# A change to a kernel

A Trainium2 kernel in raw Bass. Each change is traced through the code before it is run; then its result is given, and at the end why.

## The inputs

From the reference program:

~~~python
kernel_name = 'mk_cond_resid_d2_seqx_r2_0c5fbf'
~~~

The reference program's inputs, by name, type and shape:

~~~text
x: float32 [32, 128, 2048]
itok_B_0_7: int32 [32]
itok_B_2182_4065: int32 [32]
itok_B_78_3631: int32 [32]
_lenS: int32 [32]
L0_cond_W_sess: float32 [8, 128, 256]
L0_cond_b_sess: float32 [8, 256]
L0_cond_W2: float32 [256, 128]
L0_cond_b2: float32 [128]
L1_cond_log_dt: float32 [128]
L1_cond_C: float32 [128, 64, 2]
L1_cond_log_A_real: float32 [128, 64]
L1_cond_A_imag: float32 [128, 64]
L1_cond_D: float32 [128]
~~~

## The kernel

This version passes the check below. Parts that the changes do not touch are left out, as marked.

~~~python
import math
from contextlib import ExitStack
import concourse.bass as bass
from concourse import mybir
F32 = mybir.dt.float32
BF16 = mybir.dt.bfloat16
I32 = mybir.dt.int32
ACT = mybir.ActivationFunctionType
ALU = mybir.AluOpType
P = 128
B, CH, L = 32, 128, 2048
HID, SESS, MODES = 256, 8, 64
T = 128
SUP = 2 * T
NSUP = L // SUP
BLK = 512
NBLK = L // BLK
NPAR = 6
F, RHO, ALPHA, BETA, GAIN_D, GAIN_O = range(NPAR)
KPAD = 3 * T
LOG2E = math.log2(math.e)
LN2_HI = 0.693359375
LN2_LO = math.log(2.0) - LN2_HI
POWERS = (1.0, 16.0, float(SUP))
NPOW = len(POWERS)
ROUND = 1.5 * 2.0 ** 23
TWO_PI = 6.283185
def session_and_state_space_layer(nc, x, sid, seq_len, out_len, chan_count, w_sess, b_sess, w2, b2,
                                  log_dt, c_in, log_a, a_imag, d_in, out):
    ctx = ExitStack()
    with ctx:
        def sb(name, shape, dt=F32):
            return ctx.enter_context(nc.sbuf_tensor(name, shape, dt))
        def sem(name):
            return ctx.enter_context(nc.semaphore(name))
        def pair(name, shape, dt=F32, n=2):
            return [sb(f"{name}{i}", shape, dt) for i in range(n)]
        mid_dram = nc.dram_tensor("mid_scratch", [NSUP // 2, B, CH, 2 * SUP], F32, kind="Internal").ap()
        kpad_dram = nc.dram_tensor("kernel_scratch", [CH, 2, KPAD], BF16, kind="Internal").ap()
# ... lines 40 to 94 left out
        SLOTS, GH = 4, 2
# ... lines 96 to 118 left out
        bank = [ctx.enter_context(nc.psum_tensor(f"bank{i}", [P, 512], F32)) for i in range(8)]
# ... lines 120 to 190 left out
        def wait(eng, s, value):
            if not isinstance(value, int) or value > 0:
                eng.wait_ge(s, value)
        def peeled(eng, count, body):
            body(0, True, False)
            with eng.Fori(1, count - 1) as i:
                body(i, False, False)
            body(count - 1, False, True)
        def pair_row(table, j, n, outer):
            v = table[:, :, bass.ds(j * GH, GH)].rearrange("p r g -> p g r")
            return v.unsqueeze(3).to_broadcast([P, GH, 16, n]) if outer else v.unsqueeze(2).to_broadcast([P, GH, n, 16])
        def w_count(b, s):
            return (b - s) * (16 // BPI) + 16
        def x_table(link, eng, rows, cols, tmp, s=None):
            n = rows.stop - rows.start
            row = lambda p: par_t[:, p, cols].unsqueeze(1).to_broadcast([P, n, cols.stop - cols.start])
            link(eng.tensor_tensor(tmp[0][:, 0:n, cols], l_re[:, rows, cols], row(ALPHA), ALU.mult), False)
            link(eng.tensor_tensor(tmp[1][:, 0:n, cols], l_im[:, rows, cols], row(BETA), ALU.mult))
            link(eng.tensor_tensor(x1[:, rows, cols], tmp[0][:, 0:n, cols], tmp[1][:, 0:n, cols], ALU.add), True, s)
        BPI = 2
        NI1 = B // BPI
        XCH = 3 * CH // 4
        AHEAD = 3
        HPI = SLOTS * GH
        NI2 = CH // HPI
        PPI = SLOTS
        KA = 1024 // SUP
        @block.sync
        def _(sp):
# ... lines 220 to 239 left out
            HALF = L // 2
            def load_block(b, s, q):
                cols = slice(q * BLK, (q + 1) * BLK)
                sp.dma_start(x_in[s][:, cols], x[bass.ds(b, 1), :, cols].rearrange("a c t -> (a c) t")
                             ).then_inc(x_loaded[s][q], 16)
            def load_weights(b, s):
                session = sp.value_load(sid_row[0:1, bass.ds(b, 1)], min_val=0, max_val=SESS - 1)
                sp.dma_start(w_raw[s][:, :], w_sess[bass.ds(session, 1), :, :].rearrange("a c h -> (a c) h")
                             ).then_inc(w_loaded[s], 16)
# ... lines 249 to 252 left out
            def store_kernel():
                sp.wait_ge(consts, 1)
                sp.dma_start(kpad_dram[:, :, 0:T - 1], zeros[:, :, 0:T - 1]).then_inc(kpad_out, 16)
                sp.wait_ge(kernel_ready, 1)
                for g in range(4):
                    for half in range(2):
                        sp.dma_start(bass.AP(tensor=kpad_dram.tensor, offset=(g * 32 * 2 + half) * KPAD + T - 1,
                                              ap=[[16, 16], [2 * KPAD, 32], [1, 16]]),
                                      taps_half[32 * g:32 * g + 16, half, :, :]).then_inc(kpad_out, 16)
# ... lines 262 to 285 left out
            def load_group(g, s):
                src = bass.AP(tensor=mid_dram.tensor, offset=0,
                              ap=[[CH * 2 * SUP, P], [2 * SUP, CH], [1, 2 * SUP]])
                sp.dma_start(xt[s][:, :, :, :].rearrange("p g a t -> p g (a t)"),
                             src[:, bass.ds(g * GH, GH), :]).then_inc(xt_loaded[s], 16)
                src = bass.AP(tensor=kpad_dram.tensor, offset=0, ap=[[1, P], [KPAD, 2 * CH], [1, SUP]])
                sp.dma_start(toep[s][:, :, :, :].rearrange("p g c t -> p (g c) t"),
                             src[:, bass.ds(g * 2 * GH, 2 * GH), :]).then_inc(toep_loaded[s], 16)
            for s in range(SLOTS):
                load_group(s, s)
            def store_pairs(i, first, last):
                for q in range(PPI):
                    j = i * PPI + q
                    sp.wait_ge(o_ready, GH * j + GH)
                    for k in range(KA):
                        c0 = k * 2 * SUP
                        sp.dma_start(out[:, bass.ds(GH * j, GH), c0:c0 + 2 * SUP],
                                     o_sb[q % 2][k * B:(k + 1) * B, :, :, :].rearrange("b g a t -> b g (a t)")
                                     ).then_inc(o_stored[q % 2], 16)
                    if not last:
                        load_group((i + 1) * SLOTS + q, q)
# ... lines 307 to 312 left out
            def link(ins, waits=True, s=None):
                steps[0] += 1
                ins.then_inc(pool_step, 1)
                if waits:
                    pool.wait_ge(pool_step, steps[0])
# ... lines 318 to 354 left out
            def low_half(i, u):
                n, s, q = i * BPI * NBLK + u, u // NBLK % BPI, u % NBLK
                pool.wait_ge(x_high, n + 1)
                pool.tensor_tensor(x_lo[:, q, :], x_in[s][:, q * BLK:(q + 1) * BLK], x_hi[:, q, :],
                                   ALU.subtract).then_inc(x_low, 1)
            def add_x(i, u):
                n, s, q = i * BPI * NBLK + u, u // NBLK % BPI, u % NBLK
                cols = slice(q * BLK, (q + 1) * BLK)
                pool.wait_ge(mid_masked, n + 1)
                if q % 2 == 0:
                    wait(pool, mid_stored[s][q // 2], 16 * i)
                pool.tensor_tensor(
                    mid_out[s][:, cols].rearrange("p (c t) -> p c t", t=T)[:, :, T - 1::-1],
                    mid_m[u % 2][:, :].rearrange("p (c t) -> p c t", t=T),
                    x_in[s][:, cols].rearrange("p (c t) -> p c t", t=T), ALU.add).then_inc(mid_added, 1)
            for u in range(AHEAD):
                low_half(0, u)
            def blocks_pool(i, first, last):
                for u in range(BPI * NBLK):
                    if not (last and u >= BPI * NBLK - AHEAD):
                        low_half(i, u + AHEAD)
                    if not (first and u < 2):
                        add_x(i - 1 if u < 2 else i, (u - 2) % (BPI * NBLK))
            peeled(pool, NI1, blocks_pool)
            for u in (-2, -1):
                add_x(NI1 - 1, BPI * NBLK + u)
            def powers(j, q):
                wait(pool, e_low, j - 1)
                wait(pool, e_ready, j)
                pool.tensor_tensor(etmp[0][:, :, :, :], pair_row(l_re, j, 16, True), pair_row(z1, j, 16, False),
                                   ALU.mult).then_inc(e_step, 1)
                pool.tensor_tensor(etmp[1][:, :, :, :], pair_row(l_im, j, 16, True), pair_row(z2, j, 16, False),
                                   ALU.mult).then_inc(e_step, 1)
                pool.wait_ge(e_step, 2 * j + 2)
                pool.tensor_tensor(e32[q % 2][:, :, :, :], etmp[0][:, :, :, :], etmp[1][:, :, :, :],
                                   ALU.add).then_inc(e_ready, 1)
            def state_low(j, q):
                pool.wait_ge(s_high, j + 1)
                pool.tensor_tensor(s_lo[q % 2][:, :, :], s32[q % 2][:, :, :], s_hi[q % 2][:, :, :],
                                   ALU.subtract).then_inc(s_low, 1)
            def add_input(h, u):
                s, g = u // GH, u % GH
                pool.wait_ge(y_masked, h + 1)
                if g == 0:
                    wait(pool, o_stored[s % 2], (h - u % (2 * GH)) // (2 * GH) * (16 * KA) if isinstance(h, int)
                         else (h - u % (2 * GH)) * (16 * KA // (2 * GH)))
                pool.tensor_tensor(
                    o_sb[s % 2][:, g, :, :].rearrange("p a (c t) -> p a c t", t=T),
                    y_m[u % 2].rearrange("p a (c t) -> p a c t", t=T),
                    xt[s][:, g, :, :].rearrange("p a (c t) -> p a c t", t=T)[:, :, :, T - 1::-1],
                    ALU.add).then_inc(o_ready, 1)
            pool.wait_ge(tables_ready, 1)
            powers(0, 0)
            powers(1, 1)
            def pairs_pool(i, first, last):
                for q in range(PPI):
                    j = i * PPI + q
                    start = first and q == 0
                    if not start:
                        state_low(j - 1, q + 1)
                    if not (last and q >= PPI - 2):
                        powers(j + 2, (q + 2) % PPI)
                    if not start:
                        for g in range(GH):
                            add_input(GH * (j - 1) + g, (GH * (q - 1) + g) % HPI)
            peeled(pool, NI2, pairs_pool)
            state_low(CH // GH - 1, PPI - 1)
            for g in range(GH):
                add_input(CH - GH + g, HPI - GH + g)
        @block.scalar
        def _(act):
            act.wait_ge(waves_in, 1)
            act.activation(hv[4][:, :], hv[2][:, :], ACT.Sin, scale=TWO_PI).then_inc(waves, 1)
            act.activation(hv[5][:, :], hv[2][:, :], ACT.Sin, scale=TWO_PI / 2).then_inc(waves, 1)
            act.activation(hv[6][:, :], par[:, RHO, 0, :], ACT.Tanh, scale=-0.5).then_inc(waves, 1)
            act.wait_ge(waves_in, 2)
            act.activation(seed[:, :, :], seed[:, :, :], ACT.Tanh, scale=-0.5).then_inc(waves, 1)
            act.wait_ge(waves_in, 4)
            act.activation(seed_im[:, :, :], seed_im[:, :, :], ACT.Sin, scale=TWO_PI).then_inc(waves, 1)
            act.activation(seed_re[:, :, :], seed_re[:, :, :], ACT.Sin, scale=TWO_PI).then_inc(waves, 1)
            def weights_high(b, s):
                act.wait_ge(w_loaded[s], w_count(b, s))
                act.wait_ge(col_ready, b + 1)
                wait(act, hid_ready, 2 * NBLK * (b - 1))
                act.activation(w_hi[s][:, :], w_raw[s][:, :], ACT.Copy, scale=batch_col[s][:, 0:1]).then_inc(w_high, 1)
            weights_high(0, 0)
            def copy_taps(g):
                act.wait_ge(pe_setup, 4)
                rows = slice(32 * g, 32 * g + 16)
                act.activation(taps[rows, :, :], bank[7][rows, :].rearrange("p (h r) -> p h r", r=16), ACT.Copy
                               ).then_inc(taps_copied, 1)
            def gelus(i, first, last):
                for u in range(BPI * NBLK):
                    n = i * BPI * NBLK + u
                    wait(act, g_low, n - 1)
                    for h in range(2):
                        act.wait_ge(hid_ready, 2 * n + h + 1)
                        act.activation(g32[:, u % 2, h, :], hid_ps[u % 2][h][:, :], ACT.Gelu,
                                       bias=batch_col[u // NBLK][:, 2 + h:3 + h]
                                       ).then_inc(gelu_done, 1)
                    act.wait_ge(gelu_done, 2 * n + 2)
                    wait(act, mid_ready, n - 3)
                    act.activation(g_hi[u % 4][:, :, :], g32[:, u % 2, :, :], ACT.Copy).then_inc(g_high, 1)
                    if u % NBLK == 1 and not (last and u > NBLK):
                        weights_high(i * BPI + u // NBLK + 1, (u // NBLK + 1) % BPI)
                    if first and u >= NBLK:
                        copy_taps(u - NBLK)
            peeled(act, NI1, gelus)
            def high(dst, src, s):
                act.activation(dst, src, ACT.Copy).then_inc(s, 1)
            def state_high(j, q):
                act.wait_ge(state_ready, 4 * j + 4)
                wait(act, y_done, GH * (j - 1))
                high(s_hi[q % 2][:, :, :], s32[q % 2][:, :, :], s_high)
            def input_high(h, u):
                act.wait_ge(u_turned, h + 1)
                wait(act, y_local, h - 3)
                high(u_hi[u % 4][:, :, :], up_ps[:, :].rearrange("p (c k) -> p c k", c=2), u_high)
            def matrix_high(j):
                act.wait_ge(b_made, j + 1)
                wait(act, v_done, j)
                high(b_hi[:, :, :], bt_ps[:, :].rearrange("p (g c) -> p g c", g=GH), b_high)
            def powers_high(j, q):
                act.wait_ge(e_ready, j + 1)
                wait(act, y_done, GH * (j - 3))
                high(e_hi[q % 4][:, :, :], e32[q % 2][:, :, :, :].rearrange("p g a b -> p g (a b)"), e_high)
            def diagonals(dst, k, q, s):
                for g in range(GH):
                    act.activation(dst[:, g, :], ident[:, :], ACT.Copy, scale=cols[q % 2][:, k, g:g + 1]).then_inc(s, 1)
            def gain_diagonals(j, q):
                act.wait_ge(cols_ready, j + 1)
                wait(act, gain_low, j)
                diagonals(gain, 0, q, gain_diag)
            def gains_high(j, q):
                act.wait_ge(gain_ready, GH * j + GH)
                wait(act, b_made, j - 1)
                high(gain_hi[q % 2][:, :, :], gain[:, :, :], gain_high)
            def step_diagonals(j, q, k):
                if k == 2:
                    wait(act, state_added, 4 * (j - 1))
                    act.wait_ge(cols_ready, j + 1)
                diagonals((r_sb if k == 2 else r2_sb)[q % 2], k, q, r_diag)
            def halves(i, first, last):
                for q in range(PPI):
                    j = i * PPI + q
                    end, end2 = last and q == PPI - 1, last and q >= PPI - 2
                    if not end:
                        gains_high(j + 1, q + 1)
                        input_high(GH * (j + 1), GH * (q + 1))
                        step_diagonals(j + 1, q + 1, 2)
                        matrix_high(j + 1)
                        input_high(GH * (j + 1) + 1, GH * (q + 1) + 1)
                        step_diagonals(j + 1, q + 1, 4)
                    state_high(j, q)
                    if not end2:
                        gain_diagonals(j + 2, q + 2)
                        powers_high(j + 2, q + 2)
            gain_diagonals(0, 0)
            powers_high(0, 0)
            gains_high(0, 0)
            for k in (2, 4):
                step_diagonals(0, 0, k)
            matrix_high(0)
            for g in range(GH):
                input_high(g, g)
            gain_diagonals(1, 1)
            powers_high(1, 1)
            peeled(act, NI2, halves)
        @block.vector
        def _(dve):
            done = {}
            def link(ins, waits=True, s=None):
                s = s or dve_step
                done[s.name] = done.get(s.name, 0) + 1
                ins.then_inc(s, 1)
                if waits:
                    dve.wait_ge(s, done[s.name])
            def ts(o, i, a, op0, b=None, op1=ALU.bypass, waits=True, s=None):
                if b is None:
                    link(dve.tensor_scalar(o, i, a, None, op0), waits, s)
                else:
                    link(dve.tensor_scalar(o, i, a, b, op0, op1), waits, s)
            def tt(o, a, b, op, waits=True, s=None):
                link(dve.tensor_tensor(o, a, b, op), waits, s)
            def stt(o, a, c, op0, b, op1, waits=True, s=None):
                link(dve.scalar_tensor_tensor(o, a, c, b, op0, op1), waits, s)
            def copy(o, i, waits=True, s=None):
                link(dve.tensor_copy(o, i), waits, s)
            dve.wait_ge(modes_in, 16 * 4)
            n_, r_, q_, y_ = (e[:, :] for e in ex)
            ts(n_, expin[:, :], LOG2E, ALU.mult, ROUND, ALU.add)
            ts(n_, n_, ROUND, ALU.subtract)
            ts(n_, n_, -126.0, ALU.max, 127.0, ALU.min)
            stt(r_, n_, -LN2_HI, ALU.mult, expin[:, :], ALU.add)
            stt(r_, n_, -LN2_LO, ALU.mult, r_, ALU.add)
            ts(ex_i[:, :], n_, 127.0, ALU.add, 2.0 ** 23, ALU.mult, waits=False)
            ts(q_, r_, 1.0 / 5040, ALU.mult)
            for k in (720, 120, 24, 6, 2, 1):
                stt(q_, q_, 1.0 / k, ALU.add, r_, ALU.mult)
            stt(y_, q_, 1.0, ALU.add, ex_i[:, :].bitcast(F32), ALU.mult)
            ar, dt = ex[3][:, 0:MODES], ex[3][:, MODES:MODES + 1]
            h_ = [m[:, :] for m in hv]
            for a in range(2):
                ts(par[:, F, a, :], aim[:, :], dt, ALU.mult, 1.0 / (2 * math.pi), ALU.mult, waits=False)
                ts(par[:, RHO, a, :], ar, dt, ALU.mult, s=to_pe if a == 1 else None)
            f = par[:, F, 0, :]
            ts(h_[3], f, ROUND, ALU.add)
            ts(h_[3], h_[3], ROUND, ALU.subtract)
            tt(h_[2], f, h_[3], ALU.subtract, s=waves_in)
            dve.wait_ge(params_in, 16 * (6 + 4 + KA))
            dve.wait_ge(consts, 1)
            copy(onehot[:, :], sid8[:, :], waits=False)
            copy(ccf[:, :], cc_i[:, :], waits=False)
            copy(batch_t[:, :, 1], len_i[:, :], waits=False)
            copy(w2hi[:, :, :], w2_raw[:, :, :], waits=False)
            copy(blend_t[:, 0, 0:1], olen_i[:, :])
            ts(onehot[:, :], onehot[:, :], part[0:SESS, :], ALU.is_equal, s=to_pe)
            ts(batch_t[:, :, 0], ccf[:, :], part[:, :], ALU.is_gt, waits=False)
            tt(w2lo[:, :, :], w2_raw[:, :, :], w2hi[:, :, :], ALU.subtract, waits=False)
            ts(thr[:, :], thr[:, :], blend_t[:, 0, 0:1], ALU.add)
            for a in range(2):
                ts(omask[:, a, :], time_row[:, 0:SUP], thr[:, a:a + 1], ALU.is_lt, waits=False)
            dve.wait_ge(pe_setup, 1)
            copy(par_t[:, 0:2, :], bank[5][:, 0:2 * CH].rearrange("p (c h) -> p c h", c=2))
            turns, whole = (m[:, :, :] for m in seed_t)
            for k, r in enumerate(POWERS):
                ts(seed[:, k, :], par_t[:, RHO, :], r, ALU.mult, waits=False)
                ts(turns[:, k, :], par_t[:, F, :], r, ALU.mult, waits=k == NPOW - 1)
            dve.drain().then_inc(waves_in, 1)
            for dst in (seed_im, seed_re):
                ts(whole, turns, ROUND, ALU.add)
                ts(whole, whole, ROUND, ALU.subtract)
                tt(dst[:, :, :], turns, whole, ALU.subtract, s=waves_in)
                if dst is seed_im:
                    ts(turns, turns, 0.25, ALU.add)
            tt(h_[7], ar, ar, ALU.mult, waits=False)
            tt(h_[8], aim[:, :], aim[:, :], ALU.mult)
            tt(h_[7], h_[7], h_[8], ALU.add)
            link(dve.reciprocal(h_[7], h_[7]))
            dve.wait_ge(waves, 4)
            ts(whole, seed[:, :, :], -1.0, ALU.mult, 1.0, ALU.add)
            link(dve.reciprocal(whole, whole))
            stt(seed[:, :, :], seed[:, :, :], 1.0, ALU.add, whole, ALU.mult)
            dve.wait_ge(waves, 6)
            tt(seed_im[:, :, :], seed_im[:, :, :], seed[:, :, :], ALU.mult, waits=False)
            tt(seed_re[:, :, :], seed_re[:, :, :], seed[:, :, :], ALU.mult)
            dve.drain().then_inc(seeds_ready, 1)
            stt(h_[5], h_[5], -2.0, ALU.mult, h_[5], ALU.mult, waits=False)
            ts(h_[8], h_[6], -1.0, ALU.mult, 1.0, ALU.add)
            link(dve.reciprocal(h_[8], h_[8]))
            stt(h_[6], h_[6], 2.0, ALU.mult, h_[8], ALU.mult)
            stt(h_[9], h_[6], 1.0, ALU.add, h_[4], ALU.mult, waits=False)
            stt(h_[8], h_[5], 1.0, ALU.add, h_[6], ALU.mult)
            tt(h_[8], h_[8], h_[5], ALU.add)
            tt(h_[0], h_[8], ar, ALU.mult, waits=False)
            tt(h_[1], h_[9], aim[:, :], ALU.mult, waits=False)
            tt(h_[2], h_[8], aim[:, :], ALU.mult, waits=False)
            tt(h_[3], h_[9], ar, ALU.mult)
            tt(h_[10], h_[1], h_[0], ALU.subtract, waits=False)
            stt(h_[11], h_[2], -1.0, ALU.mult, h_[3], ALU.subtract)
            tt(h_[10], h_[10], h_[7], ALU.mult, waits=False)
            tt(h_[11], h_[11], h_[7], ALU.mult)
            cr, ci = cc2[:, :, 0], cc2[:, :, 1]
            tt(h_[0], h_[10], cr, ALU.mult, waits=False)
            tt(h_[1], h_[11], ci, ALU.mult, waits=False)
            tt(h_[4], h_[11], cr, ALU.mult, waits=False)
            tt(h_[5], h_[10], ci, ALU.mult)
            ts(h_[8], h_[8], 1.0, ALU.add, waits=False)
            tt(h_[2], h_[0], h_[1], ALU.subtract, waits=False)
            tt(h_[3], h_[4], h_[5], ALU.add)
            tt(h_[0], h_[2], h_[8], ALU.mult, waits=False)
            tt(h_[1], h_[3], h_[9], ALU.mult, waits=False)
            tt(h_[4], h_[2], h_[9], ALU.mult, waits=False)
            tt(h_[5], h_[3], h_[8], ALU.mult)
            tt(h_[6], h_[0], h_[1], ALU.subtract, waits=False)
            tt(h_[7], h_[4], h_[5], ALU.add)
            for k, a, row, factor in ((ALPHA, 0, 2, 2.0), (ALPHA, 1, 3, -2.0), (BETA, 0, 3, -2.0), (BETA, 1, 2, -2.0),
                                      (GAIN_D, 0, 6, 2.0), (GAIN_D, 1, 6, -2.0), (GAIN_O, 0, 7, -2.0), (GAIN_O, 1, 7, -2.0)):
                ts(par[:, k, a, :], h_[row], factor, ALU.mult, waits=False)
            dve.drain().then_inc(to_pe, 1)
            sq_re, sq_im = (e32[k][:, :, :, :].rearrange("p g a b -> p (g a b)").rearrange("p (k h) -> p k h", h=CH)
                            for k in range(2))
            tmp = [m[:, :].rearrange("p (r h) -> p r h", h=CH) for m in mid_out]
            copy(sq_re[:, 0, :], seed_re[:, 0, :], waits=False)
            copy(sq_im[:, 0, :], seed_im[:, 0, :])
            def squared(re_out, im_out, re, im):
                tt(tmp[0][:, 0, :], re, re, ALU.mult, waits=False)
                tt(tmp[1][:, 0, :], im, im, ALU.mult, waits=False)
                stt(im_out, re, 2.0, ALU.mult, im, ALU.mult)
                tt(re_out, tmp[0][:, 0, :], tmp[1][:, 0, :], ALU.subtract)
            for k in range(3):
                squared(sq_re[:, k + 1, :], sq_im[:, k + 1, :], sq_re[:, k, :], sq_im[:, k, :])
            top, low = slice(0, MODES), slice(MODES, P)
            for z, one, none in ((z1, top, low), (z2, low, top)):
                link(dve.memset(z[one, 0, :], 1.0), False)
                link(dve.memset(z[none, 0, :], 0.0))
            for k in range(4):
                n = 1 << k
                re_n = sq_re[:, k, :].unsqueeze(1).to_broadcast([P, n, CH])
                im_n = sq_im[:, k, :].unsqueeze(1).to_broadcast([P, n, CH])
                old, new = slice(0, n), slice(n, 2 * n)
                for dst, a, b, op in ((z1, z1, z2, ALU.add), (z2, z2, z1, ALU.subtract)):
                    tt(tmp[0][:, old, :], a[:, old, :], re_n, ALU.mult, waits=False)
                    tt(tmp[1][:, old, :], b[:, old, :], im_n, ALU.mult)
                    tt(dst[:, new, :], tmp[0][:, old, :], tmp[1][:, old, :], op)
            dve.wait_ge(pe_setup, 2)
            copy(batch_t[:, :, 2:4], bank[7][:, 0:2 * B].rearrange("p (c b) -> p b c", c=2), waits=False)
            dve.wait_ge(pe_setup, 3)
            copy(par_t[:, 2:NPAR, :], bank[6][:, :].rearrange("p (c h) -> p c h", c=4), s=par_ready)
            copy(blend_t[:, 0:2, :], par_t[:, GAIN_D:GAIN_O + 1, :], waits=False)
            copy(blend_t[:, 2, :], seed_re[:, 2, :], waits=False)
            squared(blend_t[:, 4, :], blend_t[:, 5, :], seed_re[:, 2, :], seed_im[:, 2, :])
            ts(blend_t[:, 3, :], seed_im[:, 2, :], sgn[:, :], ALU.mult, waits=False)
            ts(blend_t[:, 5, :], blend_t[:, 5, :], sgn[:, :], ALU.mult)
            dve.wait_ge(l_ready, 1)
            x_table(link, dve, slice(0, 16), slice(0, XCH), tmp, to_pe)
            def kernel_taps(g):
                dve.wait_ge(taps_copied, g + 1)
                one = slice(32 * g, 32 * g + 1)
                tt(taps[one, :, 0], taps[one, :, 0], d_rows[one, :], ALU.add)
                if g == 3:
                    link(dve.tensor_copy(taps_half[:, 0, :, :], taps[:, :, :]))
                    tt(taps_half[:, 1, :, :], taps[:, :, :], taps_half[:, 0, :, :], ALU.subtract, s=kernel_ready)
                    dve.drain().then_inc(tables_ready, 1)
            def batch_columns(b, s):
                wait(dve, mask_ready, NBLK * (b - 1))
                dve.tensor_copy(batch_col[s][:, :], batch_t[:, bass.ds(b, 1), :].rearrange("p a c -> p (a c)")
                                ).then_inc(col_ready, 1)
            def weights_low(b, s):
                dve.wait_ge(w_high, b + 1)
                dve.scalar_tensor_tensor(w_lo[s][:, :], w_raw[s][:, :], batch_col[s][:, 0:1], w_hi[s][:, :],
                                         ALU.mult, ALU.subtract).then_inc(w_ready, 1)
            def high_half(i, u):
                n, s, q = i * BPI * NBLK + u, u // NBLK % BPI, u % NBLK
                dve.wait_ge(x_loaded[s][q], 16 * i + 16 + 16 * (u // (BPI * NBLK)))
                wait(dve, hid_ready, 2 * n - 6)
                dve.tensor_copy(x_hi[:, q, :], x_in[s][:, q * BLK:(q + 1) * BLK]).then_inc(x_high, 1)
            def time_mask(n, u):
                cols = slice(u % NBLK * BLK, (u % NBLK + 1) * BLK)
                wait(dve, mid_masked, n - 3)
                dve.tensor_scalar(tmask[u % 4][:, :], time_row[:, cols], batch_col[u // NBLK][:, 1:2], None,
                                  ALU.is_lt).then_inc(mask_ready, 1)
            def mask_block(n, u):
                dve.wait_ge(mid_ready, n + 1)
                dve.wait_ge(mask_ready, n + 1)
                wait(dve, mid_added, n - 1)
                dve.scalar_tensor_tensor(mid_m[u % 2][:, :], mid_ps[u % 2][:, :], b2_col[:, :], tmask[u % 4][:, :],
                                         ALU.add, ALU.mult).then_inc(mid_masked, 1)
            def blocks(i, first, last):
                for u in range(BPI * NBLK):
                    n, b = i * BPI * NBLK + u, i * BPI + u // NBLK
                    next_batch = (b + 1, (u // NBLK + 1) % BPI)
                    dve.wait_ge(g_high, n + 1)
                    wait(dve, mid_ready, n - 3)
                    dve.tensor_tensor(g_lo[u % 4][:, :, :], g32[:, u % 2, :, :], g_hi[u % 4][:, :, :],
                                      ALU.subtract).then_inc(g_low, 1)
                    if u % NBLK == 0 and not (last and u >= NBLK):
                        batch_columns(*next_batch)
                    if not (first and u < 2):
                        mask_block(n - 2, (u - 2) % (BPI * NBLK))
                    time_mask(n, u)
                    if not (last and u >= BPI * NBLK - AHEAD):
                        high_half(i, u + AHEAD)
                    if u % NBLK == 1 and not (last and u >= NBLK):
                        weights_low(*next_batch)
                    if first and u >= NBLK:
                        kernel_taps(u - NBLK)
            batch_columns(0, 0)
            high_half(0, 0)
            weights_low(0, 0)
            for u in range(1, AHEAD):
                high_half(0, u)
            peeled(dve, NI1, blocks)
            for u in (-2, -1):
                mask_block(B * NBLK + u, BPI * NBLK + u)
            def columns(j, q):
                wait(dve, r_ready, 2 * GH * (j - 1))
                dve.tensor_copy(cols[q % 2][:, :, :], blend_t[:, :, bass.ds(GH * j, GH)]).then_inc(cols_ready, 1)
            def off_diagonals(dst, k, q, s):
                for g in range(GH):
                    dve.scalar_tensor_tensor(dst[:, g, :], swap[:, :], cols[q % 2][:, k + 1, g:g + 1], dst[:, g, :],
                                             ALU.mult, ALU.add).then_inc(s, 1)
            def gains(j, q):
                dve.wait_ge(gain_diag, GH * j + GH)
                off_diagonals(gain, 0, q, gain_ready)
            def gains_low(j, q):
                dve.wait_ge(gain_high, j + 1)
                dve.tensor_tensor(gain_lo[q % 2][:, :, :], gain[:, :, :], gain_hi[q % 2][:, :, :],
                                  ALU.subtract).then_inc(gain_low, 1)
            def transition(j, q, k):
                dve.wait_ge(r_diag, 2 * GH * j + k // 2 * GH)
                off_diagonals((r_sb if k == 2 else r2_sb)[q % 2], k, q, r_ready)
            def keep_states(k, j, q):
                if k == 0:
                    dve.wait_ge(v_done, j + 1)
                    wait(dve, s_low, j - 1)
                    dst, src, n = 4, 0, 3
                else:
                    dve.wait_ge(state_added, 4 * j + k)
                    dst, src, n = (k, 3 + k, 1) if k < 4 else (5, 1, 3)
                dve.tensor_copy(s32[q % 2][:, :, dst * B:(dst + n) * B],
                                v_ps[q % 2][:, :, src * B:(src + n) * B]
                                ).then_inc(state_first if k == 0 else state_ready, 1)
            def input_low(h, u):
                dve.wait_ge(u_high, h + 1)
                dve.tensor_tensor(u_lo[u % 4][:, :, :], up_ps[:, :].rearrange("p (c k) -> p c k", c=2),
                                  u_hi[u % 4][:, :, :], ALU.subtract).then_inc(u_low, 1)
            def matrix_low(j):
                dve.wait_ge(b_high, j + 1)
                dve.tensor_tensor(b_lo[:, :, :], bt_ps[:, :].rearrange("p (g c) -> p g c", g=GH), b_hi[:, :, :],
                                  ALU.subtract).then_inc(b_low, 1)
            def powers_low(j, q):
                dve.wait_ge(e_high, j + 1)
                dve.tensor_tensor(e_lo[q % 4][:, :, :], e32[q % 2][:, :, :, :].rearrange("p g a b -> p g (a b)"),
                                  e_hi[q % 4][:, :, :], ALU.subtract).then_inc(e_low, 1)
            def mask_output(h, u):
                dve.wait_ge(y_done, h + 1)
                wait(dve, o_ready, h - 1)
                dve.tensor_tensor(y_m[u % 2], y_ps[u % 4][:, :].rearrange("p (a t) -> p a t", a=2),
                                  omask[:, :, :], ALU.mult).then_inc(y_masked, 1)
            columns(0, 0)
            columns(1, 1)
            gains(0, 0)
            powers_low(0, 0)
            gains_low(0, 0)
            transition(0, 0, 2)
            transition(0, 0, 4)
            matrix_low(0)
            input_low(0, 0)
            input_low(1, 1)
            keep_states(0, 0, 0)
            gains(1, 1)
            def pairs_dve(i, first, last):
                for q in range(PPI):
                    j = i * PPI + q
                    start, end, end2 = first and q == 0, last and q == PPI - 1, last and q >= PPI - 2
                    h, u = GH * j, GH * q
                    keep_states(1, j, q)
                    if not end:
                        gains_low(j + 1, q + 1)
                        powers_low(j + 1, q + 1)
                    keep_states(2, j, q)
                    if not end:
                        input_low(h + 2, u + 2)
                        transition(j + 1, q + 1, 2)
                    keep_states(3, j, q)
                    if not end:
                        matrix_low(j + 1)
                        input_low(h + 3, u + 3)
                    keep_states(4, j, q)
                    if not start:
                        mask_output(h - 2, u + 2)
                    if not end:
                        transition(j + 1, q + 1, 4)
                    if not end2:
                        columns(j + 2, q + 2)
                    if not end:
                        keep_states(0, j + 1, q + 1)
                    if not start:
                        mask_output(h - 1, u + 3)
                    if not end2:
                        gains(j + 2, q + 2)
            peeled(dve, NI2, pairs_dve)
            for g in range(GH):
                mask_output(CH - GH + g, HPI - GH + g)
        @block.tensor
        def _(pe):
            def turn_rows(bank_, rows):
                for at, k in enumerate(rows):
                    ins = pe.transpose(bank_[:, at * CH:(at + 1) * CH], par[:, k, :, :].rearrange("p a m -> p (a m)"),
                                       ident[:, :])
                ins.then_inc(pe_setup, 1)
            pe.wait_ge(consts, 1)
            pe.wait_ge(to_pe, 1)
            turn_rows(bank[5], (F, RHO))
            pe.wait_ge(to_pe, 2)
            for h in range(2):
                ins = pe.matmul(bank[7][:, h * B:(h + 1) * B], bs_raw[:, h * P:(h + 1) * P], onehot[:, :],
                                start=True, stop=True)
            ins.then_inc(pe_setup, 1)
            pe.wait_ge(to_pe, 3)
            turn_rows(bank[6], (ALPHA, BETA, GAIN_D, GAIN_O))
            def kernel_products():
                pe.wait_ge(to_pe, 4)
                pe.wait_ge(x1_ready, 1)
                for h in range(CH):
                    g, c = h // 32, h % 32 * 16
                    ins = pe.matmul(bank[7][32 * g:32 * g + 16, c:c + 16], x1[:, :, h], z1[:, :, h],
                                    start=True, stop=True)
                ins.then_inc(pe_setup, 1)
            def hidden(i, n, u):
                s, q = u // NBLK, u % NBLK
                pe.wait_ge(x_low, n + 1)
                if q == 0:
                    pe.wait_ge(w_ready, i * BPI + s + 1)
                for h in range(2):
                    wait(pe, gelu_done, 2 * n - 3 + h)
                    cols = slice(h * P, (h + 1) * P)
                    o = hid_ps[u % 2][h][:, :]
                    pe.matmul(o, w_hi[s][:, cols], x_hi[:, q, :], start=True, stop=False)
                    pe.matmul(o, w_hi[s][:, cols], x_lo[:, q, :], start=False, stop=False)
                    pe.matmul(o, w_lo[s][:, cols], x_hi[:, q, :], start=False, stop=True).then_inc(hid_ready, 1)
            def project(n, u):
                pe.wait_ge(g_low, n + 1)
                wait(pe, mid_masked, n - 1)
                o = mid_ps[u % 2][:, :]
                for h in range(2):
                    pe.matmul(o, w2hi[:, h, :], g_hi[u % 4][:, h, :], start=h == 0, stop=False)
                    pe.matmul(o, w2lo[:, h, :], g_hi[u % 4][:, h, :], start=False, stop=False)
                    ins = pe.matmul(o, w2hi[:, h, :], g_lo[u % 4][:, h, :], start=False, stop=h == 1)
                ins.then_inc(mid_ready, 1)
            def blocks_pe(i, first, last):
                for u in range(BPI * NBLK):
                    n = i * BPI * NBLK + u
                    hidden(i, n, u)
                    if first and u == 1:
                        kernel_products()
                    if not (first and u < 2):
                        project(n - 2, (u - 2) % (BPI * NBLK))
            peeled(pe, NI1, blocks_pe)
            for u in (-2, -1):
                project(B * NBLK + u, BPI * NBLK + u)
            def three(out_, left_hi, left_lo, right_hi, right_lo, start, stop, skip=False):
                pe.matmul(out_, left_hi, right_hi, start=start, stop=False, skip_group_check=skip)
                pe.matmul(out_, left_hi, right_lo, start=False, stop=False, skip_group_check=skip)
                return pe.matmul(out_, left_lo, right_hi, start=False, stop=stop, skip_group_check=skip)
            def turn(i, h, u):
                s, g = u // GH, u % GH
                if g == 0:
                    pe.wait_ge(xt_loaded[s], 16 * i + 16)
                wait(pe, u_low, h)
                for c in range(2):
                    for a in range(2):
                        o = (c * 2 + a) * P
                        ins = pe.transpose(up_ps[:, o:o + P], xt[s][:, g, a, c * T:(c + 1) * T], ident[:, :])
                ins.then_inc(u_turned, 1)
            def input_matrices(j, q):
                pe.wait_ge(e_low, j + 1)
                pe.wait_ge(gain_low, j + 1)
                wait(pe, b_low, j)
                for g in range(GH):
                    for c in range(2):
                        o, t = g * SUP + c * P, slice(c * T, (c + 1) * T)
                        ins = three(bt_ps[:, o:o + P], e_hi[q % 4][:, g, t], e_lo[q % 4][:, g, t],
                                    gain_hi[q % 2][:, g, :], gain_lo[q % 2][:, g, :], start=True, stop=True)
                ins.then_inc(b_made, 1)
            def state_inputs(j, q):
                pe.wait_ge(u_low, GH * j + GH)
                pe.wait_ge(b_low, j + 1)
                wait(pe, state_ready, 4 * (j - 1))
                for g in range(GH):
                    k = q % 2 * 2 + g
                    o = v_ps[q % 2][:, g, 0:7 * B]
                    three(o, b_hi[:, g, P:2 * P], b_lo[:, g, P:2 * P], u_hi[k][:, 0, 0:7 * B], u_lo[k][:, 0, 0:7 * B],
                          start=g == 0, stop=False, skip=g == 1)
                    ins = three(o, b_hi[:, g, 0:P], b_lo[:, g, 0:P], u_hi[k][:, 1, 0:7 * B],
                                u_lo[k][:, 1, 0:7 * B], start=False, stop=True, skip=g == 1)
                ins.then_inc(v_done, 1)
            def carry(k, j, q):
                if k == 0:
                    pe.wait_ge(r_ready, 2 * GH * j + 2 * GH)
                    pe.wait_ge(state_first, j + 1)
                else:
                    pe.wait_ge(state_ready, 4 * j + k)
                dst, src, n = ((4, 4, 3), (5, 1, 1), (6, 2, 1), (1, 1, 3))[k]
                step = r2_sb if k in (1, 2) else r_sb
                for g in range(GH):
                    ins = pe.matmul(v_ps[q % 2][:, g, dst * B:(dst + n) * B], step[q % 2][:, g, :],
                                    s32[q % 2][:, g, src * B:(src + n) * B], start=False, stop=True,
                                    skip_group_check=True)
                ins.then_inc(state_added, 1)
            def local(i, j, q, g, a):
                k = q % 2 * 2 + g
                if a == 0:
                    wait(pe, y_masked, GH * j + g - 3)
                    if g == 0:
                        pe.wait_ge(toep_loaded[q], 16 * i + 16)
                y, t = y_ps[k], toep[q]
                o, cols = a * SUP, slice(a * P, (a + 1) * P)
                three(y[:, o:o + SUP], u_hi[k][:, 0, cols], u_lo[k][:, 0, cols], t[:, g, 0, :], t[:, g, 1, :],
                      start=a == 0, stop=False, skip=True)
                ins = three(y[:, o + T:o + SUP], u_hi[k][:, 1, cols], u_lo[k][:, 1, cols], t[:, g, 0, 0:T],
                            t[:, g, 1, 0:T], start=False, stop=False, skip=True)
                if a == 1:
                    ins.then_inc(y_local, 1)
            def from_state(j, q, g):
                if g == 0:
                    pe.wait_ge(s_low, j + 1)
                for a in range(2):
                    cols = slice(a * P, (a + 1) * P)
                    ins = three(y_ps[q % 2 * 2 + g][:, a * SUP:(a + 1) * SUP], s_hi[q % 2][:, g, cols],
                                s_lo[q % 2][:, g, cols], e_hi[q % 4][:, g, :], e_lo[q % 4][:, g, :],
                                start=False, stop=True, skip=True)
                ins.then_inc(y_done, 1)
            pe.wait_ge(tables_ready, 1)
            pe.wait_ge(gelu_done, 2 * B * NBLK)
            pe.wait_ge(mid_masked, B * NBLK)
            input_matrices(0, 0)
            for g in range(GH):
                turn(0, g, g)
            state_inputs(0, 0)
            def pairs_pe(i, first, last):
                for q in range(PPI):
                    j = i * PPI + q
                    start, end = first and q == 0, last and q == PPI - 1
                    nq = (q + 1) % PPI
                    ni = i + 1 if nq == 0 else i
                    carry(0, j, q)
                    if not end:
                        turn(ni, GH * (j + 1), GH * nq)
                    local(i, j, q, 0, 0)
                    carry(1, j, q)
                    local(i, j, q, 0, 1)
                    if not end:
                        input_matrices(j + 1, nq)
                    carry(2, j, q)
                    if not end:
                        turn(ni, GH * (j + 1) + 1, GH * nq + 1)
                    if not start:
                        from_state(j - 1, q + 3, 0)
                    carry(3, j, q)
                    local(i, j, q, 1, 0)
                    if not end:
                        state_inputs(j + 1, q + 1)
                    if not start:
# ... lines 980 to 984 left out
_INS = ["x", "itok_B_0_7", "itok_B_2182_4065", "itok_B_78_3631", "_lenS", "L0_cond_W_sess", "L0_cond_b_sess",
        "L0_cond_W2", "L0_cond_b2", "L1_cond_log_dt", "L1_cond_C", "L1_cond_log_A_real", "L1_cond_A_imag",
        "L1_cond_D"]
def kernel(**inputs):
# ... lines 989 to 994 left out
    for name in _INS:
        a = _np.ascontiguousarray(inputs[name])
        arrays[f"in_{name}_dram"] = a
        args.append(nc.dram_tensor(f"in_{name}_dram", a.shape, _mybir.dt.from_np(a.dtype), kind="ExternalInput").ap())
    out = nc.dram_tensor("out_dram", (B, CH, L), _mybir.dt.float32, kind="ExternalOutput").ap()
# ... lines 1000 to 1003 left out
~~~

## The check

Each version is built for the chip and then run in the instruction-level simulator with its race detector on. The run must end, and the outputs must be finite and agree with the reference within bounds. A version can fail by a data race, a semaphore race, a deadlock, NaN or inf, wrong values, a read of memory that it has not written, or a refusal by the build. The simulator fills memory that was never written with NaN and refuses most reads of bytes that still belong to an earlier tile.

## Change 1, to the kernel above

~~~diff
--- before.py
+++ after.py
@@ -502,12 +502,14 @@
                         gains_high(j + 1, q + 1)
                         input_high(GH * (j + 1), GH * (q + 1))
                         step_diagonals(j + 1, q + 1, 2)
+                    if not end2:
+                        gain_diagonals(j + 2, q + 2)
+                    if not end:
                         matrix_high(j + 1)
                         input_high(GH * (j + 1) + 1, GH * (q + 1) + 1)
                         step_diagonals(j + 1, q + 1, 4)
                     state_high(j, q)
                     if not end2:
-                        gain_diagonals(j + 2, q + 2)
                         powers_high(j + 2, q + 2)
             gain_diagonals(0, 0)
             powers_high(0, 0)
@@ -784,6 +786,7 @@
             input_low(1, 1)
             keep_states(0, 0, 0)
             gains(1, 1)
+            powers_low(1, 1)
             def pairs_dve(i, first, last):
                 for q in range(PPI):
                     j = i * PPI + q
@@ -792,7 +795,6 @@
                     keep_states(1, j, q)
                     if not end:
                         gains_low(j + 1, q + 1)
-                        powers_low(j + 1, q + 1)
                     keep_states(2, j, q)
                     if not end:
                         input_low(h + 2, u + 2)
@@ -808,12 +810,13 @@
                         transition(j + 1, q + 1, 4)
                     if not end2:
                         columns(j + 2, q + 2)
+                        gains(j + 2, q + 2)
                     if not end:
                         keep_states(0, j + 1, q + 1)
                     if not start:
                         mask_output(h - 1, u + 3)
                     if not end2:
-                        gains(j + 2, q + 2)
+                        powers_low(j + 2, q + 2)
             peeled(dve, NI2, pairs_dve)
             for g in range(GH):
                 mask_output(CH - GH + g, HPI - GH + g)
~~~

### Trace

1. The hunks, in order.
- ACT `halves`: `gain_diagonals(j + 2, q + 2)` moves from behind `state_high` to just behind `step_diagonals(j + 1, q + 1, 2)`. It touches `gain`, `cols`, `gain_diag`, and waits on `cols_ready` and `gain_low`.
- DVE prologue: `powers_low(1, 1)` is added (`e32[1]`, `e_hi[1]`, `e_lo[1]`, `e_high`, `e_low`).
- DVE loop: `powers_low(j + 1, q + 1)` leaves the place behind `gains_low`.
- DVE loop: `gains(j + 2, q + 2)` moves up behind `columns`, and `powers_low(j + 2, q + 2)` takes the end of the trip.

2. Does the new prologue call have its producer ahead of it? `powers_low(1, 1)` needs `e_high` >= 2. ACT issues `powers_high(0, 0)` and `powers_high(1, 1)` before `peeled(act, NI2, halves)`. The second needs `e_ready` >= 2, which the two Pool prologue calls supply. Before it, ACT `gain_diagonals(1, 1)` needs `cols_ready` >= 2 and `gain_low` >= 1, both supplied by `columns(1, 1)` and `gains_low(0, 0)`, ahead on DVE. ACT's earlier `input_high` calls need `u_turned` 1 and 2; the second turn needs `u_low` 1, supplied by `input_low(0, 0)`. The prologue completes.

3. Does the earlier power split overwrite bytes in use? At trip j it writes `e_lo[(j+2)%4]`, last read by `from_state(j-2)`. Its wait `e_high` >= j+3 follows ACT's `wait(act, y_done, GH * ((j+2) - 3))`, that is 2(j-1), the completion of pair j-2. At j=2 it writes slot 0 after `y_done` >= 2; at j=5 slot 3 after 8. The last call, j=61, writes pair 63 into slot 3 after `y_done` >= 120. For `e32`, Pool `powers(j+2)` waits for `e_low` >= j+1, covering pair j, the former holder of `e32[j%2]`. The protections travel with the function.

4. Total calls for `e_low`: pairs 0 and 1 in the prologue, then pairs 2 to 63 for j=0 to 61, which is 64. The tail guard `end2` omits j=62 and 63. The count matches CH/GH = 64.

5. The moved `gain_diagonals(j + 2, ...)` has two waits:
`act.wait_ge(cols_ready, j + 1)`
`wait(act, gain_low, j)`
where its parameter is the pair number. In trip 0 the pair is 2, so the values are `cols_ready` >= 3 and `gain_low` >= 2. The latter comes from `gains_low(1, 1)`, behind `keep_states(1, 0, 0)`, which needs `state_added` >= 1 from `carry(0, 0, 0)`. That needs only `r_ready` >= 4 and `state_first` >= 1, both from the prologue. It is reachable.

6. Who raises `cols_ready` to 3? Only `columns` increments it. The prologue supplies 2, and the third is `columns(2, 2)` in DVE trip 0. The DVE order before it is `keep_states(1)`, `gains_low(1)`, `keep_states(2)`, `input_low(2)`, `transition(1, 1, 2)`, `keep_states(3)`, `matrix_low(1)`, `input_low(3)`, `keep_states(4)`, `transition(1, 1, 4)`, then `columns(2, 2)`.

7. Can DVE reach that call while ACT stands at `cols_ready` >= 3? ACT has issued `gains_high(1)`, `input_high(2)` and the k=2 diagonals, so `transition(1, 1, 2)` with `r_diag` >= 6 can pass. `matrix_low(1)` then runs `dve.wait_ge(b_high, j + 1)`, which is `b_high` >= 2. The prologue `matrix_high(0)` gave 1; the second increment is `matrix_high(1)`, placed behind the moved `gain_diagonals(2, 2)`. ACT therefore waits for DVE's `columns(2, 2)`, and DVE waits for ACT's `matrix_high(1)`.

8. Could another path break the cycle? Even past that point, `input_low(3, 3)` needs `u_high` >= 4 and `transition(1, 1, 4)` needs `r_diag` >= 4+4 = 8. Both producers also lie behind the blocked ACT call. The Trainium skill states that ACT and DVE queues are strict FIFO, so later calls cannot slip forward. The hidden part of `pairs_pe` increments on the PE side and cannot issue `columns`.

9. For a middle trip such as j=20, the same relation would hold: ACT needs `cols_ready` >= 23 before `matrix_high(21)`, while DVE needs `b_high` >= 22 before `columns(22)`. The final two trips omit the call, but trip 0 already never completes. The early `gains` move waits for `gain_diag` >= 2j+6 after `columns`; this is not reached.

10. The moved memory accesses of steps 2 to 4 are ordered. The ACT/DVE cycle in trip 0 is independent of timing and is met before any `out` store. The forecast is a deadlock.

Verdict before the run: it deadlocks (chance of passing: 2 in 100).

### Result

The version deadlocked.

~~~text
DeadlockException: Deadlock detected!
simulate(): machine quiescent with 18 timeline(s) still parked — deadlock:
  core 0 I-1443: parked on SemWait { wait: SyncWait { sync_type: semaphore, id: 171, ant_name: Some("cols_ready"), wait_mode: sem_ge_imm, wait_value: Some(3), wait_reg: None }, receive_overhead_ns: 4 }
  core 0 I-2502: parked on SemWait { wait: SyncWait { sync_type: semaphore, id: 163, ant_name: Some("b_high"), wait_mode: sem_ge_imm, wait_value: Some(2), wait_reg: None }, receive_overhead_ns: 7 }
  core 0 I-336: parked on SemWait { wait: SyncWait { sync_type: semaphore, id: 159, ant_name: Some("o_ready"), wait_mode: sem_ge_imm, wait_value: Some(2), wait_reg: None }, receive_overhead_ns: 0 }
[cut]
~~~

## Trying a fix

Step 7 holds: `I-1443` is ACT's moved `gain_diagonals(2, 2)` at `cols_ready` >= 3, and `I-2502` is DVE's `matrix_low(1)` at `b_high` >= 2. The repair must put `columns(j + 2, q + 2)` ahead of `matrix_low(j + 1)`, keeping every moved call.

~~~diff
--- before.py
+++ after.py
@@ -800,4 +800,6 @@
                         input_low(h + 2, u + 2)
                         transition(j + 1, q + 1, 2)
+                    if not end2:
+                        columns(j + 2, q + 2)
                     keep_states(3, j, q)
                     if not end:
@@ -810,5 +812,4 @@
                         transition(j + 1, q + 1, 4)
                     if not end2:
-                        columns(j + 2, q + 2)
                         gains(j + 2, q + 2)
                     if not end:
~~~

ACT then needs only `gains_low(j + 1)` and `columns(j + 2)`, both ahead of `matrix_low(j + 1)` on DVE. `columns` still waits for `r_ready` >= 4(j + 1), reached in the trip before, so pair j's readers of the reused `cols` are finished. Its total stays 64. The late `powers_low` needs `powers_high(j + 2)`, which can follow `keep_states(4)`. The remaining risk is a hidden order fault in the left-out tail of `pairs_pe`; it looks small. Chance of passing: 90 in 100.

The patched version passed the check.

The run confirms that the cycle is gone and that the reordered calls end with right values; the patched version was not run on a chip. The patch cures the fault and keeps every moved call. "reached in the trip before" fails for trip 0, where the prologue's transitions give `r_ready` >= 4. The start of the trip would serve too. No run tested a hunk of the change alone. The forecast's risk in the left-out tail of `pairs_pe` was a guess; it did not show.

## Why change 1 failed

The rule comes from the code: with `columns` and `matrix_low` in one queue on DVE, ACT may not wait for the `cols_ready` of pair j+2 ahead of `matrix_high(j + 1)` unless `columns(j + 2)` stands ahead of `matrix_low(j + 1)`. In the kernel before the change the ACT call stood behind `state_high`, after everything DVE needs before `columns`. I-336, the wait for `o_ready` >= 2, is a consequence: no output is added in trip 0.

A chip would hang too (not run): the waits are real, and the skill pages give ACT and DVE strict FIFO queues.

The trace in hindsight. The forecast was right. Step 7 decided it, with step 6 supplying the DVE order. Recounted, `r_diag` >= 6 and 8, `u_high` >= 4, the `e_low` total of 64, `y_done` >= 2, 8 and 120, and 23 against 22 at j=20 hold. The result settles that nothing in the left-out part of `pairs_pe`, named in step 8, breaks the cycle. The failing run cannot show the memory ordering of steps 2 to 4 in later trips; the patched version keeps those moves and its pass supports it.

To carry over. When a block with waits is hoisted on one in-order engine, find the call that raises each awaited semaphore on the other engine, and check whether that call queues behind a wait for something now issued after the hoisted block.
